# A change to a kernel

A Trainium2 kernel in Tile for eight cores. Each change is traced through the code before it is run; then its result is given, and at the end why.

## The inputs

From the reference program:

~~~python
kernel_name = 'mk_prb_d1_jaxref_r4_5e4d83'
~~~

The reference program's inputs, by name, type and shape, before any split over the cores:

~~~text
L0_attn_x: bfloat16 [2, 1024, 512]
L0_attn_Wq: bfloat16 [512, 512]
L0_attn_Wk: bfloat16 [512, 512]
L0_attn_Wv: bfloat16 [512, 512]
L0_attn_Wg: bfloat16 [512, 512]
L0_attn_Wo: bfloat16 [512, 512]
L0_attn_gamma: bfloat16 [512]
L0_attn_beta: bfloat16 [512]
L0_ffn_up_kernel: bfloat16 [512, 2048]
L0_ffn_up_bias: bfloat16 [2048]
L0_ffn_down_kernel: bfloat16 [2048, 512]
L0_ffn_down_bias: bfloat16 [512]
~~~

## The kernel

This version passes the check below. Lines that stand in the diff are not repeated here, as marked.

~~~python
import concourse.bass as bass
import concourse.tile as tile
from concourse import mybir
BF = mybir.dt.bfloat16
F32 = mybir.dt.float32
I16 = mybir.dt.int16
A = mybir.AluOpType
ACT = mybir.ActivationFunctionType
X = mybir.AxisListType.X
D = 512
EPS = 1e-5
_CORES8 = ("core_a", "core_b", "hbm")
def input_shard_spec():
    head = (("core_b", "hbm"), None)
    return {
        "L0_attn_Wq": head,
        "L0_attn_Wk": head,
        "L0_attn_Wv": head,
        "L0_attn_Wg": head,
        "L0_ffn_up_kernel": (None, _CORES8),
        "L0_ffn_down_kernel": (_CORES8, None),
    }
def kernel(tc: tile.TileContext, ins: dict, outs: list) -> None:
    nc = tc.nc
    x = ins["L0_attn_x"]
    out = outs[0]
    V, S, P, T = nc.vector, nc.scalar, nc.gpsimd, nc.tensor
    with (
# ... lines 29 to 35 stand in the diff
        wup = mk([128, 8, 1024], BF, "wup")
        wdn = mk([128, 8, 1024], BF, "wdn")
        yr = mk([128, 8, 128], BF, "yr")
        gath = mk([128, 8, 2, 512], BF, "gath")
# ... lines 40 to 78 stand in the diff
            P.affine_select(out=ident[:], in_=ident[:], compare_op=A.not_equal, fill=1.0, base=0,
                            pattern=[[-1, 128]], channel_multiplier=1)
            L = mk([128, 4, 32], BF, "Lmat")
            Lc = mk([128, 4, 32], BF, "Lc")
            P.memset(L[:], 1.0)
            P.affine_select(out=L[:], in_=L[:], compare_op=A.is_ge, fill=0.0, base=0,
                            pattern=[[32, 4], [1, 32]], channel_multiplier=-1)
            P.affine_select(out=L[:], in_=L[:], compare_op=A.is_ge, fill=0.0, base=-16,
                            pattern=[[-32, 4], [0, 32]], channel_multiplier=1)
            P.affine_select(out=L[:], in_=L[:], compare_op=A.is_ge, fill=0.0, base=31,
                            pattern=[[32, 4], [0, 32]], channel_multiplier=-1)
            P.memset(Lc[:], -1.0)
            P.affine_select(out=Lc[:], in_=Lc[:], compare_op=A.is_gt, fill=0.0, base=0,
                            pattern=[[-32, 4], [-1, 32]], channel_multiplier=1)
            P.affine_select(out=Lc[:], in_=Lc[:], compare_op=A.is_ge, fill=0.0, base=15,
                            pattern=[[32, 4], [0, 32]], channel_multiplier=-1)
            P.affine_select(out=Lc[:], in_=Lc[:], compare_op=A.is_ge, fill=0.0, base=0,
                            pattern=[[-32, 4], [0, 32]], channel_multiplier=1)
            P.tensor_tensor(out=L[:], in0=L[:], in1=Lc[:], op=A.add)
            H = mk([128, 8], BF, "Hmat")
            P.memset(H[:], 1.0)
            P.affine_select(out=H[:], in_=H[:], compare_op=A.is_ge, fill=0.0, base=0,
                            pattern=[[-16, 8]], channel_multiplier=1)
            P.affine_select(out=H[:], in_=H[:], compare_op=A.is_ge, fill=0.0, base=15,
                            pattern=[[16, 8]], channel_multiplier=-1)
            cm = mk([128, 4, 32], I16, "cmask")
            P.memset(cm[:], 1)
            cmask = mk([128, 8, 32], I16, "cmask8")
            for g in range(4):
                P.affine_select(out=cm[32 * g:32 * g + 32, 0, :], in_=cm[32 * g:32 * g + 32, 0, :],
                                compare_op=A.is_ge, fill=0, base=0, pattern=[[1, 32]], channel_multiplier=-1)
            V.tensor_copy(cmask[:], cm[:, 0:1, :].to_broadcast([128, 8, 32]))
            onesm = mk([128, 128], BF, "onesm")
            P.memset(onesm[:], 1.0)
            Asb = []
            for h in range(4):
# ... lines 115 to 137 stand in the diff
                                op0=A.bitwise_or)
                V.tensor_scalar(out=pe[:], in0=pe[:], scalar1=1.0, scalar2=96.0, op0=A.max, op1=A.mult)
# ... lines 140 to 407 stand in the diff
~~~

## The check

Each version is built for the chip and then run in the instruction-level simulator with its race detector on. The run must end, and the outputs must be finite and agree with the reference within bounds. A version can fail by a data race, a semaphore race, a deadlock, NaN or inf, wrong values, a read of memory that it has not written, or a refusal by the build. The simulator fills memory that was never written with NaN and refuses most reads of bytes that still belong to an earlier tile. Tile gives a tile its slot at its first write; tiles of one tag take their slots in the order in which the code first writes them, while other ready work may be reordered; a deadlock over slots is found when the kernel is built.

## Change 1, to the kernel above

~~~diff
--- before.py
+++ after.py
@@ -29,7 +29,6 @@
         tc.sbuf_pool(name="sb", bufs=1) as sb,
         tc.psum_pool(name="pm", bufs=2) as pm,
         tc.psum_pool(name="pt", bufs=2) as pt,
-        tc.psum_pool(name="pg", bufs=4) as pg,
     ):
         def mk(shape, dt, name):
             return sb.tile(shape, dt, name=name)
@@ -40,39 +39,37 @@
         with tc.collective(
             replica_groups=[list(range(8))],
             shared_outs=[wup[:], wdn[:], yr[:], gath[:]],
-            sems=5,
+            sems=6,
         ) as cc:
             pid = nc.sync.partition_id()
             bidx = nc.sync.snap(pid // 4)
             up_n = mk([128, 4, 256], BF, "up_n")
             dn_n = mk([128, 2, 512], BF, "dn_n")
             nc.scalar.dma_start(out=up_n[:], in_=ins["L0_ffn_up_kernel"].rearrange("(k p) f -> p k f", p=128))
-            xb = mk([128, 8, 512], BF, "xb")
-            for hh in range(2):
-                nc.sync.dma_start(
-                    out=xb[:, 4 * hh:4 * hh + 4, :],
-                    in_=x[bass.ds(bidx, 1), 512 * hh:512 * hh + 512, :].rearrange("o (n p) d -> p (o n) d", p=128),
-                )
-            nc.scalar.dma_start(out=dn_n[:], in_=ins["L0_ffn_down_kernel"].rearrange("(k p) f -> p k f", p=128))
             wn = []
             for nm in ("q", "k", "v", "g"):
                 w = mk([128, 512], BF, "wn_" + nm)
                 nc.scalar.dma_start(out=w[:], in_=ins["L0_attn_W" + nm][:, :])
                 wn.append(w)
+            xb = mk([128, 8, 512], BF, "xb")
+            for hh in range(4):
+                nc.sync.dma_start(
+                    out=xb[:, 2 * hh:2 * hh + 2, :],
+                    in_=x[bass.ds(bidx, 1), 256 * hh:256 * hh + 256, :].rearrange("o (n p) d -> p (o n) d", p=128),
+                )
+            nc.sync.dma_start(out=dn_n[:], in_=ins["L0_ffn_down_kernel"].rearrange("(k p) f -> p k f", p=128))
             xo = mk([128, 2, 512], BF, "xo")
             nc.sync.dma_start(
                 out=xo[:], in_=x[:, bass.ds(pid * 128, 128), :].rearrange("b p d -> p b d"))
+            ubr = mk([8, 256], BF, "ubr")
+            gbr = mk([8, 128], BF, "gbr")
+            cb = mk([3, 512], BF, "cb")
+            nc.sync.dma_start(out=ubr[:], in_=ins["L0_ffn_up_bias"].rearrange("(r f) -> r f", r=8))
+            nc.sync.dma_start(out=gbr[0:4, :], in_=ins["L0_attn_gamma"].rearrange("(r f) -> r f", r=4))
+            nc.sync.dma_start(out=gbr[4:8, :], in_=ins["L0_attn_beta"].rearrange("(r f) -> r f", r=4))
+            nc.sync.dma_start(out=cb[2:3, :], in_=ins["L0_ffn_down_bias"].rearrange("(r f) -> r f", r=1))
             wo_n = mk([128, 4, 512], BF, "wo_n")
             nc.sync.dma_start(out=wo_n[:], in_=ins["L0_attn_Wo"].rearrange("(k p) f -> p k f", p=128))
-            gam = mk([128, 512], BF, "gam")
-            bet = mk([128, 512], BF, "bet")
-            dbi = mk([128, 512], BF, "dbi")
-            nc.sync.dma_start(out=gam[:], in_=ins["L0_attn_gamma"][:].partition_broadcast(128))
-            nc.sync.dma_start(out=bet[:], in_=ins["L0_attn_beta"][:].partition_broadcast(128))
-            nc.sync.dma_start(out=dbi[:], in_=ins["L0_ffn_down_bias"][:].partition_broadcast(128))
-            ubi = mk([128, 16], BF, "ubi")
-            with nc.allow_non_contiguous_dma(reason="small bias"):
-                nc.sync.dma_start(out=ubi[:], in_=ins["L0_ffn_up_bias"].rearrange("(t p) -> p t", p=128))
             nc.scalar.preload_act_table_set("natural_log_exp_and_others")
             ident = mk([128, 128], BF, "ident")
             P.memset(ident[:], 0.0)
@@ -115,23 +112,31 @@
                 a = mk([128, 8, 32], BF, f"A{h}")
                 P.memset(a[:], 0.0)
                 Asb.append(a)
-            def quant(wt, tag):
-                am = mk([128, 32], F32, tag + "am")
-                V.tensor_reduce(out=am[:], in_=wt[:].rearrange("p j b -> p b j"), axis=X, op=A.max,
-                                apply_absolute_value=True)
-                ab = mk([128, 32], BF, tag + "ab")
+            nhalf = mk([128, 2], F32, "nhalf")
+            P.memset(nhalf[:], -0.5)
+            sel = mk([3, 128], BF, "sel")
+            P.memset(sel[:], 1.0)
+            P.memset(sel[0:1, :], 0.0)
+            nmu = mk([3, 256], BF, "nmu")
+            P.memset(nmu[:], 0.0)
+            def quant(pq, wt, G, B, tag):
+                am = mk([128, G, B], F32, tag + "am")
+                V.tensor_reduce(out=am[:], in_=pq, axis=X, op=A.max, apply_absolute_value=True)
+                ab = mk([128, G, B], BF, tag + "ab")
                 V.tensor_scalar(out=ab[:], in0=am[:], scalar1=1e-30, scalar2=None, op0=A.max)
-                sc4 = mk([128, 32], BF, tag + "sc4")
+                sc4 = mk([128, G, B], BF, tag + "sc4")
                 V.tensor_scalar(out=sc4[:].bitcast(I16), in0=ab[:].bitcast(I16), scalar1=0x7F80, scalar2=None,
                                 op0=A.bitwise_and)
-                sc = mk([128, 32], BF, tag + "sc")
+                sc = mk([128, G, B], BF, tag + "sc")
                 V.tensor_scalar(out=sc[:], in0=sc4[:], scalar1=0.25, scalar2=None, op0=A.mult)
-                inv = mk([128, 32], BF, tag + "inv")
+                inv = mk([128, G, B], BF, tag + "inv")
                 V.tensor_scalar(out=inv[:].bitcast(I16), in0=sc4[:].bitcast(I16), scalar1=-1, scalar2=0x7F00 + 0x100,
                                 op0=A.mult, op1=A.add)
-                xs = mk([128, 32, 32], BF, tag + "xs")
-                V.tensor_tensor(out=xs[:], in0=wt[:], in1=inv[:].unsqueeze(1).to_broadcast([128, 32, 32]), op=A.mult)
-                pe = mk([128, 32, 32], BF, tag + "pe")
+                def over_rows(t):
+                    return t[:].unsqueeze(2).to_broadcast([128, G, 32, B])
+                xs = mk([128, G, 32, B], BF, tag + "xs")
+                V.tensor_tensor(out=xs[:], in0=wt[:], in1=over_rows(inv), op=A.mult)
+                pe = mk([128, G, 32, B], BF, tag + "pe")
                 V.tensor_scalar(out=pe[:].bitcast(I16), in0=xs[:].bitcast(I16), scalar1=0x7F80, scalar2=None,
                                 op0=A.bitwise_and)
                 V.tensor_scalar(out=xs[:].bitcast(I16), in0=xs[:].bitcast(I16), scalar1=1, scalar2=None,
@@ -140,268 +145,300 @@
                 V.tensor_tensor(out=xs[:], in0=xs[:], in1=pe[:], op=A.add)
                 V.tensor_tensor(out=xs[:], in0=xs[:], in1=pe[:], op=A.subtract)
                 V.tensor_scalar(out=xs[:], in0=xs[:], scalar1=6.0, scalar2=-6.0, op0=A.min, op1=A.max)
-                qf = mk([128, 32, 32], BF, tag + "qf")
-                V.tensor_tensor(out=qf[:].rearrange("p b j -> p j b"), in0=xs[:],
-                                in1=sc[:].unsqueeze(1).to_broadcast([128, 32, 32]), op=A.mult)
+                qf = mk([128, 1024], BF, tag + "qf")
+                V.tensor_tensor(out=qf[:].rearrange("p (g j b) -> p g j b", g=G, j=32), in0=xs[:],
+                                in1=over_rows(sc), op=A.mult)
                 return qf
-            p_up = pt.tile([128, 2, 4, 128], BF, name="p_up", tag="tr")
-            for nh in range(2):
-                for kt in range(4):
-                    T.transpose(p_up[:, nh, kt, :], up_n[:, kt, 128 * nh:128 * nh + 128], ident[:])
-            wt_up = mk([128, 32, 32], BF, "wt_up")
-            S.copy(out=wt_up[:].rearrange("p j b -> p b j"), in_=p_up[:].rearrange("p h k (b j) -> p (h k b) j", j=32))
-            q_up = quant(wt_up, "u")
-            pb_up = pt.tile([128, 4, 256], BF, name="pb_up", tag="tr")
-            for kt in range(4):
+            def quant_up():
+                p_up = pt.tile([128, 2, 512], BF, name="p_up", tag="tr")
                 for nh in range(2):
-                    b0 = nh * 16 + kt * 4
-                    T.transpose(pb_up[:, kt, 128 * nh:128 * nh + 128],
-                                q_up[:, b0:b0 + 4, :].rearrange("p b j -> p (b j)"), ident[:])
-            upq = mk([128, 1024], BF, "upq")
-            S.copy(out=upq[:], in_=pb_up[:].rearrange("p a b -> p (a b)"))
-            inc_u = cc.remote_dma_broadcast_einops(wup[:], upq[:], remote_sem=cc.sems[0], repeat="R p c -> S p R c")
-            cc.wait_inc(cc.sems[0], inc_u, acquire=[wup[:]])
-            p_dn = pt.tile([128, 4, 2, 128], BF, name="p_dn", tag="tr")
-            for dq in range(4):
-                for fh in range(2):
-                    T.transpose(p_dn[:, dq, fh, :], dn_n[:, fh, 128 * dq:128 * dq + 128], ident[:])
-            wt_dn = mk([128, 32, 32], BF, "wt_dn")
-            S.copy(out=wt_dn[:].rearrange("p j b -> p b j"), in_=p_dn[:].rearrange("p q h (b j) -> p (q h b) j", j=32))
-            q_dn = quant(wt_dn, "d")
-            pb_dn = pt.tile([128, 2, 512], BF, name="pb_dn", tag="tr")
-            for fh in range(2):
+                    for kt in range(4):
+                        T.transpose(p_up[:, nh, 128 * kt:128 * kt + 128], up_n[:, kt, 128 * nh:128 * nh + 128], ident[:])
+                wt = mk([128, 2, 32, 16], BF, "wt_up")
+                src = p_up[:].rearrange("p g (b j) -> p g b j", j=32)
+                for g in range(2):
+                    S.copy(out=wt[:, g].rearrange("p j b -> p b j"), in_=src[:, g])
+                qf = quant(src, wt, 2, 16, "u")
+                pb = pt.tile([128, 4, 256], BF, name="pb_up", tag="tr")
+                for i in range(4):
+                    for nh in range(2):
+                        T.transpose(pb[:, i, 128 * nh:128 * nh + 128], qf[:, 512 * nh + 128 * i:512 * nh + 128 * i + 128],
+                                    ident[:])
+                upq = mk([128, 4, 32, 8], BF, "upq")
+                pbv = pb[:].rearrange("p i (b j) -> p i j b", j=32)
+                for i in range(4):
+                    S.copy(out=upq[:, i], in_=pbv[:, i])
+                return cc.remote_dma_broadcast_einops(
+                    wup[:], upq[:].rearrange("p i j b -> p (i j b)"), remote_sem=cc.sems[0], repeat="R p c -> S p R c")
+            def quant_dn():
+                p_dn = pt.tile([128, 4, 256], BF, name="p_dn", tag="tr")
                 for dq in range(4):
-                    b0 = dq * 8 + fh * 4
-                    T.transpose(pb_dn[:, fh, 128 * dq:128 * dq + 128],
-                                q_dn[:, b0:b0 + 4, :].rearrange("p b j -> p (b j)"), ident[:])
-            dnq = mk([128, 1024], BF, "dnq")
-            S.copy(out=dnq[:], in_=pb_dn[:].rearrange("p a b -> p (a b)"))
-            inc_d = cc.remote_dma_broadcast_einops(wdn[:], dnq[:], remote_sem=cc.sems[1], repeat="R p c -> S p R c")
-            cc.wait_inc(cc.sems[1], inc_d, acquire=[wdn[:]])
+                    for fh in range(2):
+                        T.transpose(p_dn[:, dq, 128 * fh:128 * fh + 128], dn_n[:, fh, 128 * dq:128 * dq + 128], ident[:])
+                wt = mk([128, 4, 32, 8], BF, "wt_dn")
+                src = p_dn[:].rearrange("p g (b j) -> p g b j", j=32)
+                for g in range(4):
+                    S.copy(out=wt[:, g].rearrange("p j b -> p b j"), in_=src[:, g])
+                qf = quant(src, wt, 4, 8, "d")
+                pb = pt.tile([128, 2, 512], BF, name="pb_dn", tag="tr")
+                for i in range(2):
+                    for dq in range(4):
+                        T.transpose(pb[:, i, 128 * dq:128 * dq + 128], qf[:, 256 * dq + 128 * i:256 * dq + 128 * i + 128],
+                                    ident[:])
+                dnq = mk([128, 1024], BF, "dnq")
+                S.copy(out=dnq[:], in_=pb[:].rearrange("p a b -> p (a b)"))
+                return cc.remote_dma_broadcast_einops(wdn[:], dnq[:], remote_sem=cc.sems[1], repeat="R p c -> S p R c")
             wT = mk([128, 4, 4, 128], BF, "wT")
-            for i in range(4):
-                junk = mk([128, 512], BF, f"junk{i}")
-                sm = mk([128, 1], F32, f"wsum{i}")
-                S.activation(out=junk[:], in_=wn[i][:], func=ACT.Copy, accum_out=sm[:])
-                nm = mk([128, 1], F32, f"wnm{i}")
-                P.tensor_scalar(out=nm[:], in0=sm[:], scalar1=-1.0 / D, scalar2=None, op0=A.mult)
-                wc = mk([128, 512], BF, f"wc{i}")
-                S.activation(out=wc[:], in_=wn[i][:], func=ACT.Identity, bias=nm[:])
-                p_w = pt.tile([128, 4, 128], BF, name="p_w", tag="tr")
-                for kt in range(4):
-                    T.transpose(p_w[:, kt, :], wc[:, 128 * kt:128 * kt + 128], ident[:])
-                S.copy(out=wT[:, :, i, :], in_=p_w[:])
+            with tc.psum_pool(name="pw", bufs=4) as pw:
+                for i in (3, 2, 0, 1):
+                    junk = mk([128, 512], BF, f"junk{i}")
+                    sm = mk([128, 1], F32, f"wsum{i}")
+                    S.activation(out=junk[:], in_=wn[i][:], func=ACT.Copy, accum_out=sm[:])
+                    nm = mk([128, 128], BF, f"wnm{i}")
+                    P.tensor_scalar(out=nm[:], in0=sm[:].to_broadcast([128, 128]), scalar1=-1.0 / D, scalar2=None,
+                                    op0=A.mult)
+                    p_w = pw.tile([128, 4, 128], F32, name="p_w", tag="w")
+                    for kt in range(4):
+                        T.matmul(p_w[:, kt, :], lhsT=wn[i][:, 128 * kt:128 * kt + 128], rhs=ident[:], start=True, stop=False)
+                        T.matmul(p_w[:, kt, :], lhsT=nm[:], rhs=ident[:], start=False, stop=True)
+                    S.copy(out=wT[:, :, i, :], in_=p_w[:])
+            inc_u = quant_up()
             mv = mk([128, 8, 2], F32, "mv")
             xT = mk([128, 4, 1024], BF, "xT")
-            for n in range(8):
-                st = mk([128, 6], F32, f"st{n}")
-                V.bn_stats(out=st[:], in_=xb[:, n, :])
-                V.bn_aggr(out=mv[:, n, :], in_=st[:])
-                p_x = pt.tile([128, 4, 128], BF, name="p_x", tag="tr")
-                for kt in range(4):
-                    T.transpose(p_x[:, kt, :], xb[:, n, 128 * kt:128 * kt + 128], ident[:])
-                if n % 2 == 0:
-                    V.tensor_copy(xT[:, :, 128 * n:128 * n + 128], p_x[:])
-                else:
-                    S.copy(out=xT[:, :, 128 * n:128 * n + 128], in_=p_x[:])
+            def stats(src, dst, tag):
+                st = mk([128, 6], F32, "st" + tag)
+                V.bn_stats(out=st[:], in_=src)
+                V.bn_aggr(out=dst, in_=st[:])
             def rsqrt(outp, var_ap, n, tag):
                 lv = mk([128, n], F32, tag + "lv")
                 ve = mk([128, n], F32, tag + "ve")
                 V.tensor_scalar(out=ve[:], in0=var_ap, scalar1=EPS, scalar2=None, op0=A.add)
                 S.activation(out=lv[:], in_=ve[:], func=ACT.Ln)
-                S.activation(out=outp, in_=lv[:], func=ACT.Exp, scale=-0.5)
-            rs = mk([128, 8], F32, "rs")
-            rsqrt(rs[:], mv[:, :, 1], 8, "x")
-            nrs = mk([128, 8], F32, "nrs")
-            V.tensor_scalar(out=nrs[:], in0=rs[:], scalar1=-1.0, scalar2=None, op0=A.mult)
-            rs2 = mk([128, 8], F32, "rs2")
-            V.tensor_tensor(out=rs2[:], in0=rs[:], in1=rs[:], op=A.mult)
-            mvo = mk([128, 2, 2], F32, "mvo")
-            for t in range(2):
-                st = mk([128, 6], F32, f"sto{t}")
-                V.bn_stats(out=st[:], in_=xo[:, t, :])
-                V.bn_aggr(out=mvo[:, t, :], in_=st[:])
-            rso = mk([128, 2], F32, "rso")
-            rsqrt(rso[:], mvo[:, :, 1], 2, "xo")
-            xnT = mk([128, 4, 256], BF, "xnT")
-            xpb = mk([128, 2, 512], F32, "xpb")
-            for t in range(2):
-                xn = mk([128, 512], BF, f"xn{t}")
-                V.tensor_scalar(out=xn[:], in0=xo[:, t, :], scalar1=mvo[:, t, 0:1], scalar2=rso[:, t:t + 1],
-                                op0=A.subtract, op1=A.mult)
+                return S.activation(out=outp, in_=lv[:], func=ACT.Exp, scale=-0.5)
+            def load_xT(n):
                 p_x = pt.tile([128, 4, 128], BF, name="p_x", tag="tr")
                 for kt in range(4):
-                    T.transpose(p_x[:, kt, :], xn[:, 128 * kt:128 * kt + 128], ident[:])
-                V.tensor_copy(xnT[:, :, 128 * t:128 * t + 128], p_x[:])
-                P.tensor_tensor(out=xpb[:, t, :], in0=xo[:, t, :], in1=dbi[:], op=A.add)
+                    T.transpose(p_x[:, kt, :], xb[:, n, 128 * kt:128 * kt + 128], ident[:])
+                if n % 2:
+                    V.tensor_copy(xT[:, :, 128 * n:128 * n + 128], p_x[:])
+                else:
+                    S.copy(out=xT[:, :, 128 * n:128 * n + 128], in_=p_x[:])
+            rs = mk([128, 8], F32, "rs")
+            nrs = mk([128, 8], F32, "nrs")
+            rs2 = mk([128, 8], F32, "rs2")
             vt = mk([128, 8, 128], BF, "vt")
             ez = mk([128, 8, 128], F32, "ez")
-            for n in range(8):
-                p_vg = pm.tile([128, 256], F32, name="p_vg", tag="mm")
-                for kt in range(4):
-                    T.matmul(p_vg[:], lhsT=xT[:, kt, 128 * n:128 * n + 128],
-                             rhs=wT[:, kt, 2:4, :].rearrange("p a b -> p (a b)"), start=kt == 0, stop=kt == 3)
-                V.tensor_scalar(out=vt[:, n, :], in0=p_vg[:, 0:128], scalar1=rs2[:, n:n + 1], scalar2=32.0 ** -0.5,
-                                op0=A.mult, op1=A.mult)
-                S.activation(out=ez[:, n, :], in_=p_vg[:, 128:256], func=ACT.Exp, scale=nrs[:, n:n + 1])
-            V.tensor_scalar(out=ez[:], in0=ez[:], scalar1=1e18, scalar2=None, op0=A.min)
             gt = mk([128, 8, 128], BF, "gt")
-            S.activation(out=gt[:], in_=ez[:], func=ACT.Ln, bias=1.0)
             ep = mk([128, 1024], BF, "ep")
             en = mk([128, 1024], BF, "en")
+            q1 = mk([128, 1024], BF, "q1")
+            k1 = mk([128, 1024], BF, "k1")
+            kt_ = mk([128, 8, 128], BF, "k1t")
+            hs = mk([128, 64], F32, "hs")
+            last_exp = None
+            for n in range(8):
+                load_xT(n)
             for hf in range(2):
+                sl = slice(512 * hf, 512 * hf + 512)
+                n4 = slice(4 * hf, 4 * hf + 4)
+                for n in range(4 * hf, 4 * hf + 4):
+                    stats(xb[:, n, :], mv[:, n, :], str(n))
+                rsqrt(rs[:, n4], mv[:, n4, 1], 4, f"x{hf}")
+                V.tensor_scalar(out=nrs[:, n4], in0=rs[:, n4], scalar1=-1.0, scalar2=None, op0=A.mult)
+                V.scalar_tensor_tensor(out=rs2[:, n4], in0=rs[:, n4], scalar=32.0 ** -0.5, in1=rs[:, n4],
+                                       op0=A.mult, op1=A.mult)
+                for n in range(4 * hf, 4 * hf + 4):
+                    p_vg = pm.tile([128, 256], F32, name="p_vg", tag="mm")
+                    for kt in range(4):
+                        T.matmul(p_vg[:], lhsT=xT[:, kt, 128 * n:128 * n + 128],
+                                 rhs=wT[:, kt, 2:4, :].rearrange("p a b -> p (a b)"), start=kt == 0, stop=kt == 3)
+                    S.activation(out=ez[:, n, :], in_=p_vg[:, 128:256], func=ACT.Exp, scale=nrs[:, n:n + 1])
+                    if n % 2:
+                        S.activation(out=vt[:, n, :], in_=p_vg[:, 0:128], func=ACT.Copy, scale=rs2[:, n:n + 1])
+                    else:
+                        V.tensor_scalar(out=vt[:, n, :], in0=p_vg[:, 0:128], scalar1=rs2[:, n:n + 1], scalar2=None,
+                                        op0=A.mult)
+                V.tensor_scalar(out=ez[:, n4, :], in0=ez[:, n4, :], scalar1=1e18, scalar2=None, op0=A.min)
+                S.activation(out=gt[:, n4, :], in_=ez[:, n4, :], func=ACT.Ln, bias=1.0)
                 p_b = pm.tile([128, 512], F32, name="p_b", tag="mm")
                 for i in range(4):
+                    T.matmul(p_b[:, 128 * i:128 * i + 128], lhsT=gt[:, 4 * hf + i, :],
+                             rhs=L[:].rearrange("p a b -> p (a b)"), start=True, stop=True)
+                S.activation(out=en[:, sl], in_=p_b[:], func=ACT.Exp, scale=1.0)
+                last_exp = S.activation(out=ep[:, sl], in_=p_b[:], func=ACT.Exp, scale=-1.0)
+                p_h = pm.tile([128, 4, 8], F32, name="p_h", tag="mm")
+                for i in range(4):
+                    T.matmul(p_h[:, i, :], lhsT=gt[:, 4 * hf + i, :], rhs=H[:], start=True, stop=True)
+                V.tensor_copy(hs[:, 32 * hf:32 * hf + 32], p_h[:].rearrange("p a b -> p (a b)"))
+                for i, (dst, e) in ((1, (k1, en)), (0, (q1, ep))):
+                    p_qk = pm.tile([128, 512], F32, name="p_qk", tag="mm")
+                    for kt in range(4):
+                        T.matmul(p_qk[:], lhsT=wT[:, kt, i, :], rhs=xT[:, kt, sl], start=kt == 0, stop=kt == 3)
+                    V.scalar_tensor_tensor(out=dst[:, sl], in0=e[:, sl], scalar=1e30, in1=p_qk[:],
+                                           op0=A.min, op1=A.mult)
+                p_kt = pt.tile([128, 4, 128], BF, name="p_kt", tag="tr")
+                for i in range(4):
                     n = 4 * hf + i
-                    T.matmul(p_b[:, 128 * i:128 * i + 128], lhsT=gt[:, n, :], rhs=L[:].rearrange("p a b -> p (a b)"),
-                             start=True, stop=True)
-                sl = slice(512 * hf, 512 * hf + 512)
-                S.activation(out=ep[:, sl], in_=p_b[:], func=ACT.Exp, scale=-1.0)
-                S.activation(out=en[:, sl], in_=p_b[:], func=ACT.Exp, scale=1.0)
-            V.tensor_scalar(out=ep[:], in0=ep[:], scalar1=1e30, scalar2=None, op0=A.min)
-            V.tensor_scalar(out=en[:], in0=en[:], scalar1=1e30, scalar2=None, op0=A.min)
-            p_h = pm.tile([128, 8, 8], F32, name="p_h", tag="mm")
-            for n in range(8):
-                T.matmul(p_h[:, n, :], lhsT=gt[:, n, :], rhs=H[:], start=True, stop=True)
-            hs = mk([128, 64], F32, "hs")
-            V.tensor_copy(hs[:], p_h[:].rearrange("p a b -> p (a b)"))
+                    T.transpose(p_kt[:, i, :], k1[:, 128 * n:128 * n + 128], ident[:])
+                S.copy(out=kt_[:, n4, :], in_=p_kt[:])
             dd = mk([128, 32], F32, "dd")
             V.memset(dd[:], 0.0)
             hv = hs[:].rearrange("p (c t) -> p c t", t=2)
             ds = mk([128, 31], F32, "dsum")
             V.tensor_tensor(out=ds[:], in0=hv[:, 0:31, 1], in1=hv[:, 1:32, 0], op=A.add)
-            S.activation(out=dd[:, 0:31], in_=ds[:], func=ACT.Exp, scale=-1.0)
+            last_exp = S.activation(out=dd[:, 0:31], in_=ds[:], func=ACT.Exp, scale=-1.0)
             dfull = mk([128, 32, 32], F32, "dfull")
             P.tensor_copy(dfull[:], dd[:].unsqueeze(1).to_broadcast([128, 32, 32]))
-            q1 = mk([128, 1024], BF, "q1")
-            k1 = mk([128, 1024], BF, "k1")
-            for hf in range(2):
-                sl = slice(512 * hf, 512 * hf + 512)
-                for i, (dst, e) in enumerate(((q1, ep), (k1, en))):
-                    p_qk = pm.tile([128, 512], F32, name="p_qk", tag="mm")
-                    for kt in range(4):
-                        T.matmul(p_qk[:], lhsT=wT[:, kt, i, :], rhs=xT[:, kt, sl], start=kt == 0, stop=kt == 3)
-                    V.tensor_tensor(out=dst[:, sl], in0=p_qk[:], in1=e[:, sl], op=A.mult)
-            p_kt = pt.tile([128, 8, 128], BF, name="p_kt", tag="tr")
-            for n in range(8):
-                T.transpose(p_kt[:, n, :], k1[:, 128 * n:128 * n + 128], ident[:])
-            kt_ = mk([128, 8, 128], BF, "k1t")
-            S.copy(out=kt_[:], in_=p_kt[:])
-            pA = [pg.tile([128, 8, 32], F32, name=f"pA{h}", tag="gla") for h in range(4)]
-            for c in range(32):
-                n, s = c // 4, c % 4
+            mvo = mk([128, 2, 2], F32, "mvo")
+            for t in range(2):
+                stats(xo[:, t, :], mvo[:, t, :], f"o{t}")
+            rso = mk([128, 2], F32, "rso")
+            veo = mk([128, 2], F32, "veo")
+            V.tensor_scalar(out=veo[:], in0=mvo[:, :, 1], scalar1=EPS, scalar2=None, op0=A.add)
+            P.tensor_tensor(out=rso[:], in0=veo[:], in1=nhalf[:], op=A.pow)
+            nmo = mk([128, 2], F32, "nmo")
+            V.scalar_tensor_tensor(out=nmo[:], in0=mvo[:, :, 0], scalar=-1.0, in1=rso[:], op0=A.mult, op1=A.mult)
+            xnT = mk([128, 4, 256], BF, "xnT")
+            for t in range(2):
+                xn = mk([128, 32, 16], BF, f"xn{t}")
+                S.activation(out=xn[:], in_=xo[:, t, :].rearrange("p (b j) -> p j b", j=32), func=ACT.Identity,
+                             scale=rso[:, t:t + 1], bias=nmo[:, t:t + 1])
+                p_x = pt.tile([128, 4, 128], BF, name="p_x", tag="tr")
+                for i in range(4):
+                    T.transpose(p_x[:, i, :], xn[:, 8 * i:8 * i + 8, :].rearrange("p a b -> p (a b)"), ident[:])
+                V.tensor_copy(xnT[:, :, 128 * t:128 * t + 128], p_x[:])
+            r2 = mk([128, 2], F32, "r2")
+            P.tensor_tensor(out=r2[:], in0=rso[:], in1=rso[:], op=A.mult)
+            inc_d = quant_dn()
+            with tc.psum_pool(name="pg", bufs=1) as pg:
+                GL = pg.tile([128, 4, 2, 8, 32], F32, name="GL")
+                for c in range(32):
+                    n, s = c // 4, c % 4
+                    for h in range(4):
+                        hp = slice(32 * h, 32 * h + 32)
+                        cs = slice(32 * c, 32 * c + 32)
+                        T.matmul(GL[32 * s:32 * s + 32, h, 0, n, :], lhsT=k1[hp, cs], rhs=q1[hp, cs],
+                                 start=True, stop=True)
+                for c in range(32):
+                    n, s = c // 4, c % 4
+                    sp = slice(32 * s, 32 * s + 32)
+                    for h in range(4):
+                        hp = slice(32 * h, 32 * h + 32)
+                        T.matmul(GL[hp, s, 1, n, :], lhsT=kt_[sp, n, hp], rhs=vt[sp, n, hp], start=True, stop=True)
+                M = mk([128, 32, 8, 4], F32, "Msb")
+                for q in range(4):
+                    if q % 2:
+                        V.tensor_copy(M[:, :, :, q].rearrange("p v n -> p n v"), GL[:, q, 1])
+                    else:
+                        S.copy(out=M[:, :, :, q].rearrange("p v n -> p n v"), in_=GL[:, q, 1])
+                Tst = mk([128, 32, 32], BF, "Tst")
+                V.tensor_tensor_scan(out=Tst[:].rearrange("p a b -> p (a b)"),
+                                     data0=M[:].rearrange("p a b c -> p (a b c)"),
+                                     data1=dfull[:].rearrange("p a b -> p (a b)"), initial=0.0, op0=A.add, op1=A.mult)
                 for h in range(4):
-                    hp = slice(32 * h, 32 * h + 32)
+                    V.copy_predicated(Asb[h][:], cmask[:], GL[:, h, 0])
+                for c in range(32):
+                    n, s = c // 4, c % 4
+                    sp = slice(32 * s, 32 * s + 32)
+                    for h in range(4):
+                        hp = slice(32 * h, 32 * h + 32)
+                        T.matmul(GL[hp, s, 0, n, :], lhsT=vt[sp, n, hp], rhs=Asb[h][sp, n, :], start=n == 0, stop=False)
+                for c in range(1, 32):
+                    n, s = c // 4, c % 4
                     cs = slice(32 * c, 32 * c + 32)
-                    T.matmul(pA[h][32 * s:32 * s + 32, n, :], lhsT=k1[hp, cs], rhs=q1[hp, cs], start=True, stop=True)
-            for h in range(4):
-                V.copy_predicated(Asb[h][:], cmask[:], pA[h][:])
-            pM = [pg.tile([128, 8, 32], F32, name=f"pM{s}", tag="gla") for s in range(4)]
-            for c in range(32):
-                n, s = c // 4, c % 4
-                sp = slice(32 * s, 32 * s + 32)
-                for h in range(4):
-                    hp = slice(32 * h, 32 * h + 32)
-                    T.matmul(pM[s][hp, n, :], lhsT=kt_[sp, n, hp], rhs=vt[sp, n, hp], start=True, stop=True)
-            M = mk([128, 32, 8, 4], F32, "Msb")
-            for s in range(4):
-                S.copy(out=M[:, :, :, s].rearrange("p v n -> p n v"), in_=pM[s][:])
-            Tst = mk([128, 32, 32], BF, "Tst")
-            V.tensor_tensor_scan(out=Tst[:].rearrange("p a b -> p (a b)"), data0=M[:].rearrange("p a b c -> p (a b c)"),
-                                 data1=dfull[:].rearrange("p a b -> p (a b)"), initial=0.0, op0=A.add, op1=A.mult)
-            Tc = mk([128, 32, 32], BF, "Tc")
-            P.tensor_copy(Tc[:].rearrange("p c v -> p v c"), Tst[:])
-            pY = [pg.tile([128, 8, 32], F32, name=f"pY{s}", tag="gla") for s in range(4)]
-            for c in range(32):
-                n, s = c // 4, c % 4
-                sp = slice(32 * s, 32 * s + 32)
-                for h in range(4):
-                    hp = slice(32 * h, 32 * h + 32)
-                    T.matmul(pY[s][hp, n, :], lhsT=vt[sp, n, hp], rhs=Asb[h][sp, n, :], start=True, stop=True)
-            yi = mk([128, 8, 4, 32], F32, "yi")
-            for s in range(4):
-                S.copy(out=yi[:, :, s, :], in_=pY[s][:])
-            y = mk([128, 1024], BF, "y")
-            V.tensor_copy(y[:, 0:32], yi[:, 0, 0, :])
-            pI = [pg.tile([128, 512], F32, name=f"pI{i}", tag="gla") for i in range(2)]
-            for c in range(1, 32):
-                cs = slice(32 * c, 32 * c + 32)
-                ps = slice(32 * (c % 16), 32 * (c % 16) + 32)
-                for h in range(4):
-                    hp = slice(32 * h, 32 * h + 32)
-                    T.matmul(pI[c // 16][hp, ps], lhsT=Tc[hp, c - 1, :], rhs=q1[hp, cs], start=True, stop=True)
-            yf = yi[:].rearrange("p a b c -> p (a b c)")
-            V.tensor_tensor(out=y[:, 32:512], in0=pI[0][:, 32:512], in1=yf[:, 32:512], op=A.add)
-            V.tensor_tensor(out=y[:, 512:1024], in0=pI[1][:], in1=yf[:, 512:1024], op=A.add)
-            inc_y = cc.remote_dma_broadcast_einops(yr[:], y[:], remote_sem=cc.sems[2], rearrange="R p (S t) -> S p R t")
-            cc.wait_inc(cc.sems[2], inc_y, acquire=[yr[:]])
+                    for h in range(4):
+                        hp = slice(32 * h, 32 * h + 32)
+                        T.matmul(GL[hp, s, 0, n, :], lhsT=Tst[hp, :, c - 1], rhs=q1[hp, cs], start=False, stop=n == 7)
+                y = mk([128, 8, 4, 32], BF, "y")
+                for s in range(4):
+                    if s % 2:
+                        V.tensor_copy(y[:, :, s, :], GL[:, s, 0])
+                    else:
+                        S.copy(out=y[:, :, s, :], in_=GL[:, s, 0])
+            inc_y = cc.remote_dma_broadcast_einops(yr[:], y[:].rearrange("p n s t -> p (n s t)"),
+                                                   remote_sem=cc.sems[2], rearrange="R p (S t) -> S p R t")
+            p_g = pt.tile([128, 24], BF, name="p_g", tag="tr")
+            ubp = mk([8, 32, 8], BF, "ubp")
+            V.tensor_copy(ubp[:], ubr[:].rearrange("p (b j) -> p j b", j=32))
+            for fh in range(2):
+                T.transpose(p_g[:, 8 * fh:8 * fh + 8], ubp[:, 16 * fh:16 * fh + 16, :].rearrange("p a b -> p (a b)"),
+                            ident[0:8, 0:8])
+            T.transpose(p_g[:, 16:24], gbr[:], ident[0:8, 0:8])
+            ub = mk([128, 16], F32, "ub")
+            V.tensor_copy(ub[:], p_g[:, 0:16])
+            gf = mk([128, 4], F32, "gf")
+            V.tensor_copy(gf[:], p_g[:, 16:20])
+            gb = mk([128, 4, 2], BF, "gb")
+            V.tensor_copy(gb[:].rearrange("p c t -> p t c"), p_g[:, 16:24].rearrange("p (t c) -> p t c", t=2))
             woT = mk([128, 4, 512], BF, "woT")
-            bw = mk([128, 4], F32, "bw")
+            wgT = mk([128, 4, 512], BF, "wgT")
             for ot in range(4):
-                g = mk([128, 512], BF, f"wog{ot}")
-                P.tensor_tensor(out=g[:], in0=wo_n[:, ot, :], in1=gam[:], op=A.mult)
-                gb = mk([128, 512], BF, f"wob{ot}")
-                P.tensor_tensor(out=gb[:], in0=wo_n[:, ot, :], in1=bet[:], op=A.mult)
-                junk = mk([128, 512], BF, f"junkb{ot}")
-                S.activation(out=junk[:], in_=gb[:], func=ACT.Copy, accum_out=bw[:, ot:ot + 1])
-                sm = mk([128, 1], F32, f"wosum{ot}")
-                S.activation(out=junk[:], in_=g[:], func=ACT.Copy, accum_out=sm[:])
-                nm = mk([128, 1], F32, f"wonm{ot}")
-                P.tensor_scalar(out=nm[:], in0=sm[:], scalar1=-1.0 / D, scalar2=None, op0=A.mult)
-                P.tensor_scalar(out=g[:], in0=g[:], scalar1=nm[:, 0:1], scalar2=None, op0=A.add)
-                p_w = pt.tile([128, 4, 128], BF, name="p_w", tag="tr")
+                p_w = pt.tile([128, 4, 128], BF, name="p_wo", tag="tr")
                 for ct in range(4):
-                    T.transpose(p_w[:, ct, :], g[:, 128 * ct:128 * ct + 128], ident[:])
-                V.tensor_copy(woT[:, :, 128 * ot:128 * ot + 128], p_w[:])
-            dg = mk([128, 4, 128], BF, "dg")
-            for ot in range(4):
-                V.tensor_scalar(out=dg[:, ot, :], in0=ident[:], scalar1=bw[:, ot:ot + 1], scalar2=None, op0=A.mult)
-            ub = mk([128, 16], F32, "ub")
-            V.tensor_copy(ub[:], ubi[:])
-            hT = mk([128, 16, 256], BF, "hT")
-            for ft in range(16):
-                p_u = pm.tile([128, 256], F32, name="p_u", tag="mm")
-                r, hf = ft // 2, ft % 2
-                for kt in range(4):
-                    o = kt * 256 + hf * 128
-                    T.matmul(p_u[:], lhsT=wup[:, r, o:o + 128], rhs=xnT[:, kt, :], start=kt == 0, stop=kt == 3)
-                S.activation(out=hT[:, ft, :], in_=p_u[:], func=ACT.Gelu_apprx_tanh, bias=ub[:, ft:ft + 1])
-            ysq = mk([128, 8, 128], BF, "ysq")
-            P.tensor_tensor(out=ysq[:], in0=yr[:], in1=yr[:], op=A.mult)
-            att = mk([128, 2, 512], F32, "att")
-            for t in range(2):
-                p_s = pm.tile([128, 2], F32, name="p_s", tag="mm")
-                for j in range(4):
-                    T.matmul(p_s[:, 0:1], lhsT=yr[:, 4 * t + j, :], rhs=onesm[:, 0:1], start=j == 0, stop=j == 3)
-                for j in range(4):
-                    T.matmul(p_s[:, 1:2], lhsT=ysq[:, 4 * t + j, :], rhs=onesm[:, 0:1], start=j == 0, stop=j == 3)
-                ms = mk([128, 2], F32, f"ms{t}")
+                    T.transpose(p_w[:, ct, :], wo_n[:, ot, 128 * ct:128 * ct + 128], ident[:])
+                S.copy(out=woT[:, :, 128 * ot:128 * ot + 128], in_=p_w[:])
+            for ct in range(4):
+                V.tensor_scalar(out=wgT[:, ct, :], in0=woT[:, ct, :], scalar1=gf[:, ct:ct + 1], scalar2=None, op0=A.mult)
+            p_c = pm.tile([2, 512], F32, name="p_c", tag="mm")
+            for ct in range(4):
+                T.matmul(p_c[:], lhsT=gb[:, ct, :], rhs=woT[:, ct, :], start=ct == 0, stop=ct == 3)
+            V.tensor_copy(cb[0:2, :], p_c[:])
+            with tc.psum_pool(name="po", bufs=1) as po:
+                cc.wait_inc(cc.sems[0], inc_u, acquire=[wup[:]])
+                hT = mk([128, 16, 256], BF, "hT")
+                with tc.issue_after(last_exp.ins):
+                    for r in range(8):
+                        for fh in range(2):
+                            p_u = pm.tile([128, 256], F32, name="p_u", tag="mm")
+                            for i in range(4):
+                                o = i * 256 + fh * 128
+                                T.matmul(p_u[:], lhsT=wup[:, r, o:o + 128], rhs=xnT[:, i, :], start=i == 0, stop=i == 3)
+                            S.activation(out=hT[:, 2 * r + fh, :], in_=p_u[:], func=ACT.Gelu_apprx_tanh,
+                                         bias=ub[:, 8 * fh + r:8 * fh + r + 1])
+                cc.wait_inc(cc.sems[2], inc_y, acquire=[yr[:]])
+                ysq = mk([128, 8, 128], BF, "ysq")
+                V.tensor_tensor(out=ysq[:], in0=yr[:], in1=yr[:], op=A.mult)
+                p_m = pt.tile([1, 256], F32, name="p_m", tag="tr")
+                p_s = pt.tile([128, 2, 2], F32, name="p_s", tag="tr")
+                for t in range(2):
+                    for j in range(4):
+                        T.matmul(p_m[:, 128 * t:128 * t + 128], lhsT=onesm[:, 0:1], rhs=yr[:, 4 * t + j, :],
+                                 start=j == 0, stop=j == 3)
+                    for k, src in enumerate((yr, ysq)):
+                        for j in range(4):
+                            T.matmul(p_s[:, k, t:t + 1], lhsT=src[:, 4 * t + j, :], rhs=onesm[:, 0:1],
+                                     start=j == 0, stop=j == 3)
+                V.tensor_scalar(out=nmu[0:1, :], in0=p_m[:], scalar1=-1.0 / D, scalar2=None, op0=A.mult)
+                ms = mk([128, 2, 2], F32, "ms")
                 V.tensor_scalar(out=ms[:], in0=p_s[:], scalar1=1.0 / D, scalar2=None, op0=A.mult)
-                var = mk([128, 1], F32, f"var{t}")
-                m2 = mk([128, 1], F32, f"m2{t}")
-                V.tensor_tensor(out=m2[:], in0=ms[:, 0:1], in1=ms[:, 0:1], op=A.mult)
-                V.tensor_tensor(out=var[:], in0=ms[:, 1:2], in1=m2[:], op=A.subtract)
-                r2 = mk([128, 1], F32, f"r2{t}")
-                V.tensor_tensor(out=r2[:], in0=rso[:, t:t + 1], in1=rso[:, t:t + 1], op=A.mult)
+                var = mk([128, 2], F32, "var")
+                V.tensor_tensor(out=var[:], in0=ms[:, 0, :], in1=ms[:, 0, :], op=A.mult)
+                V.tensor_tensor(out=var[:], in0=ms[:, 1, :], in1=var[:], op=A.subtract)
                 V.tensor_tensor(out=var[:], in0=var[:], in1=r2[:], op=A.mult)
-                ry = mk([128, 1], F32, f"ry{t}")
-                rsqrt(ry[:], var[:], 1, f"y{t}")
-                V.tensor_tensor(out=ry[:], in0=ry[:], in1=rso[:, t:t + 1], op=A.mult)
-                p_o = pg.tile([128, 512], F32, name=f"p_o{t}", tag="gla")
-                for j in range(4):
-                    T.matmul(p_o[:], lhsT=yr[:, 4 * t + j, :], rhs=woT[:, j, :], start=j == 0, stop=j == 3)
-                V.scalar_tensor_tensor(out=att[:, t, :], in0=p_o[:], scalar=ry[:, 0:1], in1=xpb[:, t, :],
-                                       op0=A.mult, op1=A.add)
-            res = mk([128, 2, 512], BF, "res")
-            for t in range(2):
-                p_d = pg.tile([128, 512], F32, name=f"p_d{t}", tag="gla")
-                T.matmul(p_d[:], lhsT=onesm[:], rhs=dg[:].rearrange("p a b -> p (a b)"), start=True, stop=False)
-                for ft in range(16):
-                    r, hf = ft // 2, ft % 2
-                    T.matmul(p_d[:], lhsT=hT[:, ft, 128 * t:128 * t + 128], rhs=wdn[:, r, 512 * hf:512 * hf + 512],
-                             start=False, stop=ft == 15)
-                V.tensor_tensor(out=res[:, t, :], in0=p_d[:], in1=att[:, t, :], op=A.add)
-                inc_o = cc.remote_dma_broadcast_einops(gath[:, :, t, :], res[:, t, :], remote_sem=cc.sems[3 + t],
-                                                       repeat="R p c -> S p R c")
-                cc.wait_inc(cc.sems[3 + t], inc_o, acquire=[gath[:, :, t, :]])
-                nc.sync.dma_start(out=out[t, :, :].rearrange("(r p) d -> p r d", p=128), in_=gath[:, :, t, :])
+                V.tensor_scalar(out=var[:], in0=var[:], scalar1=EPS, scalar2=None, op0=A.add)
+                ry = mk([128, 2], F32, "ry")
+                P.tensor_tensor(out=ry[:], in0=var[:], in1=nhalf[:], op=A.pow)
+                V.tensor_tensor(out=ry[:], in0=ry[:], in1=rso[:], op=A.mult)
+                att = mk([128, 2, 512], F32, "att")
+                for t in range(2):
+                    p_o = po.tile([128, 512], F32, name=f"p_o{t}", tag=f"po{t}")
+                    for j in range(4):
+                        T.matmul(p_o[:], lhsT=yr[:, 4 * t + j, :], rhs=wgT[:, j, :], start=j == 0, stop=False)
+                    T.matmul(p_o[:], lhsT=nmu[:, 128 * t:128 * t + 128], rhs=cb[:], start=False, stop=True)
+                    V.scalar_tensor_tensor(out=att[:, t, :], in0=p_o[:], scalar=ry[:, t:t + 1], in1=xo[:, t, :],
+                                           op0=A.mult, op1=A.add)
+                cc.wait_inc(cc.sems[1], inc_d, acquire=[wdn[:]])
+                res = mk([128, 2, 512], BF, "res")
+                for k, (t, c0, c1) in enumerate(((0, 0, 512), (1, 0, 256), (1, 256, 512))):
+                    p_d = po.tile([128, c1 - c0], F32, name=f"p_d{k}", tag=("pd0", "pd1", "po0")[k])
+                    T.matmul(p_d[:], lhsT=sel[:], rhs=cb[:, c0:c1], start=True, stop=False)
+                    for r in range(8):
+                        for fh in range(2):
+                            T.matmul(p_d[:], lhsT=hT[:, 2 * r + fh, 128 * t:128 * t + 128],
+                                     rhs=wdn[:, r, 512 * fh + c0:512 * fh + c1], start=False, stop=r == 7 and fh == 1)
+                    V.tensor_tensor(out=res[:, t, c0:c1], in0=p_d[:], in1=att[:, t, c0:c1], op=A.add)
+                    inc_o = cc.remote_dma_broadcast_einops(gath[:, :, t, c0:c1], res[:, t, c0:c1],
+                                                           remote_sem=cc.sems[3 + k], repeat="R p c -> S p R c")
+                    cc.wait_inc(cc.sems[3 + k], inc_o, acquire=[gath[:, :, t, c0:c1]])
+                    nc.sync.dma_start(out=out[t, :, c0:c1].rearrange("(r p) d -> p r d", p=128),
+                                      in_=gath[:, :, t, c0:c1])
~~~

### Trace

1. Hunks in order.
 - Pools: the outer `pg` (4 banks) goes. `pw`, `pg` and `po` are opened and closed later.
 - Loads: `sems=6`; `xb` comes in four DMAs, `dn_n` moves to sync, new `ubr`, `gbr`, `cb`; `gam`, `bet`, `dbi`, `ubi` go.
 - Quantiser: shapes become `[128, G, 32, B]`, and `nhalf`, `sel`, `nmu` are new.
 - Weights: the `wT` centring moves into F32 matmuls in `pw`. The waits on `sems[0]` and `sems[1]` move away from their sends.
 - Attention: two halves; one tile `GL` replaces `pA`, `pM`, `pY`, `pI`; `Tc` and `yi` go.
 - Tail: gamma and beta are applied through `wgT`, `cb`, `nmu`, `sel`; `p_d` has three pieces on `sems[3..5]`.

2. PSUM banks. `pm` takes 2 and `pt` takes 2. `pw` has 4 buffers of [128,4,128] F32, which is 2048 bytes each. `GL` is 4*2*8*32*4 = 8192 bytes, 4 banks. `po` has tags `po0`, `po1`, `pd0`, `pd1`: 4 banks. The three pools follow one another, so the total is 8 of 8. `p_d2` takes `po0`, freed by the `att` operation for t=0, which does not depend on `p_d2`.

3. Removed names. `dbi`, `gam`, `bet`, `ubi`, `xpb`, `dg` and `bw` have no surviving reader in the diff. New names: `cb[2:3]` is written by DMA and `cb[0:2]` by `V.tensor_copy(cb[0:2, :], p_c[:])`, before `p_o` and `p_d`. `nmu` is zeroed whole and row 0 is then overwritten. `gbr` is filled by rows 0:4 and 4:8. Nothing is read unwritten.

4. Does the permutation of the up weight agree on both sides? `p_up` holds d = (b16, j32) per f. `qf` is flat (g,j,b), so slice `512*nh+128*i` has j in 8i..8i+7 and 16 values of b. `xn` uses `"p (b j) -> p j b", j=32` and transposes `xn[:, 8 * i:8 * i + 8, :]`, the same order. The output f = (b8, j32) is reordered to (j,b) by `upq`; `fh` takes j 16fh..16fh+15. The bias `ubp` uses the same order and lands in `ub[:, 8*fh+r]`, read as `8 * fh + r`. Consistent for r=0, 3 and 7.

5. Down weight: per dq, `qf` has 256 columns in (j32,b8) order; slice i has j 16i..16i+15. Its partition is jl*8+b, equal to the partition of `hT[:, 2*r+fh]`. `wdn[:, r, 512*fh+c0 : 512*fh+c1]` picks that half. Blocks of 32 along f keep one scale, since `over_rows(inv)` broadcasts [G,1,B] over j.

6. `p_w`: each kt does start=True, then start=False on the same columns, before the next start clears the bank's bits. The first gives wn[m,k] and the second gives nm[m] through `ident`. `nm` is 128 equal columns of minus the mean, so it is the correct centring. In `p_s`, the four groups per t-pair run one after another, so a later start cannot disturb an unfinished sum.

7. Algebra of the tail. `cb` rows are gamma·Wo, beta·Wo, down bias. `p_o` = yr·wgT − mu·row0, with nmu rows 1 and 2 zero. `sel` = (0,1,1) adds the other two rows in `p_d`. `att` = p_o*ry + xo. `ry` = (var*rso²+EPS)^-0.5 * rso, as before. The argument of the pow is positive barring rounding below −EPS, a risk that the old Ln form also had. GpSimd's operands `var`, `nhalf`, `ry` lie in SBUF; the Trainium skill does not say which ALU ops that engine takes in a tensor-tensor operation, so `A.pow` there stays a small doubt.

8. `GL` first phase: scores go to `GL[32*s.., h, 0, n]` from rows hp, so bank h gets only row tile h. The M products go to `GL[hp, s, 1, n]` from rows sp, so bank s gets only row tile s. For any bank b the row tile is b in both, so no two row tiles meet. M is copied out, and the scores go through `copy_predicated` with one PSUM input.

9. Second phase: are the accumulate bits right? Intra uses `start=n == 0`. For bank 1, quadrant h: c=1 starts and clears the whole bank × quadrant. c=5 (n=1) through c=29 (n=7) find clear bits and overwrite. The inter pass, c=1..31 with start=False, finds them set and adds. c=0 has no inter term, which is correct because no state precedes it. The start clears half 1's bits too, but not its data, as the Trainium skill's PSUM page states, and half 1 gets no later accumulation. Could the scheduler put n=1 before n=0? For fixed (s,h) both write the same bank of the one tile `GL`, and Tile gives two such TensorE instructions queue order, so n=0 stays ahead.

10. Second phase: row tiles. Intra in (bank s, quadrant h) comes from row tile s; inter `lhsT=Tst[hp, :, c - 1]` comes from row tile h. For s≠h, two row tiles write one bank × quadrant. The Trainium skill's PSUM page says such writes must not coincide, and queue order alone does not prevent overlap across row tiles. How close are they? Bank 1 is last written by intra at c=29; eight matmuls (c=30, c=31) follow before inter c=1, h=0. Bank 3: intra c=31, then eight inter matmuls (c=1, 2), then c=3. Bank 2 has c=31 and c=1 between. So no adjacent pair meets in one bank × quadrant at the turn. Within the inter pass row tile h always writes quadrant h, so different row tiles stay in different quadrants. The separation is by distance, not by a wait, so a simulator tracking this strictly could object; the order of the accumulated data itself follows the PE queue, where matmuls start and complete in program order.

11. State: `M` is (v,n,q), so c = 4n+q is contiguous and `dfull` is (v,c) with `dd[:,31]` = 0, which resets each v. `Tst[hp, :, c-1]` is [k, v] with a step of 32, replacing the transposing copy `Tc`. The partitions match `q1[hp, cs]`.

12. Halves: `rs[:, n4]`, `nrs` and `rs2` are written before their half's uses. `rs2` already carries 32^-0.5, so dropping scalar2 in `vt` is right. `hs` gets 32 columns per half. The 1e30 clamp moves into `scalar_tensor_tensor`, min then multiply, with one PSUM input. `kt_` halves cover n 0..7.

13. Semaphores: `sems[0]`, `[1]` and `[2]` are used once each; `3 + k` gives 3, 4, 5, within 6. `gath` pieces (0,0:512), (1,0:256), (1,256:512) are disjoint and each output DMA follows its own acquire. No send of up, down or y depends on the waits on `sems[0]`, `[1]` and `[2]`, so moving the waits later cannot make a cross-core circle.

14. Slots of `tr`: `p_m` and `p_s` are held together, which is 2 of 2, and `p_wo` was released by its copy to `woT` before them. In `quant`, `src` is read by the reduce and the copies and then released, so `pb` has room. `issue_after(last_exp.ins)` points at an Exp that depends on no Gelu. No cycle.

15. Weighing: layouts, bits, slots and semaphores close. The riskiest new access is the inter matmul into `GL[hp, s, 0, n, :]` from row tile h over intra data from row tile s; it closes on `for c in range(1, 32)` putting at least eight matmuls between reuses, with in-order completion. The remaining doubts are that bank rule and the GpSimd pow. A pass is forecast.

Verdict before the run: it passes the check (chance of passing: 73 in 100).

### Result

The version failed with a data race.

~~~text
concourse.bass_interp.WorkerRaceCondition: Worker process crashed during simulation: 1 (exit code 1), 3 (exit code 1), 6 (exit code 1), 7 (exit code 1)
Worker 1 raised bass_rust.PsumBankConflict: PSUM bank conflict (core 0): PE WRITE(GL_610) and the earlier PE WRITE(GL_610) both use PSUM bank 5, partitions 0-31, and nothing orders them: the earlier instruction is PE instruction #1104 and engine PE is only synchronized with PE instructions through #848. PSUM collision: two Tensor Engine matmuls from different row tiles (stationary operands at SBUF partitions 32 and 0, tiling mode 32x32) write the same PSUM bank quadrant (partitions 0-31 and 0-31) without ordering. The PE array runs different row tiles of one tiling mode concurrently; on trn2 t [cut]
Prior Instruction I-994 :  PE Matmult out=[dt.float32@GL_610_set+736:[[2048, 32], [1, 32]]] in=[dt.bfloat16@A0_171_set+8416:[[256, 32], [1, 32]], dt.bfloat16@vt_304_set+33664:[[1024, 32], [1, 32]]] start_tensor_calc=False stop_tensor_calc=False tile_size=(32, 32) tile_position=(32, 0) ldweights=False  layer=timed_kernel
Current Instruction I-1006 :  PE Matmult out=[dt.float32@GL_610_set+512:[[2048, 32], [1, 32]]] in=[dt.bfloat16@q1_309_set+32:[[1024, 32], [1, 32]], dt.bfloat16@Tst_872_set:[[1024, 32], [32, 32]]] start_tensor_calc=False stop_tensor_calc=False tile_size=(32, 32) tile_position=(0, 0) ldweights=False  layer=timed_kernel
Prior Instruction Traceback:
File "kernel.py", line 345, in kernel
T.matmul(GL[hp, s, 0, n, :], lhsT=vt[sp, n, hp], rhs=Asb[h][sp, n, :], start=n == 0, stop=False)
Current Instruction Traceback:
File "kernel.py", line 351, in kernel
T.matmul(
~~~

## Trying a fix

Step 10 found this overlap but trusted distance. I-994 is intra row tile 32, I-1006 inter row tile 0, both in bank 5, partitions 0-31; PE is synchronized only through #848. A copy of each bank between the passes supplies the wait and keeps the PSUM sum.

~~~diff
--- before.py
+++ after.py
@@ -344,4 +344,7 @@
                         hp = slice(32 * h, 32 * h + 32)
                         T.matmul(GL[hp, s, 0, n, :], lhsT=vt[sp, n, hp], rhs=Asb[h][sp, n, :], start=n == 0, stop=False)
+                y = mk([128, 8, 4, 32], BF, "y")
+                for s in range(4):
+                    V.tensor_copy(y[:, :, s, :], GL[:, s, 0])
                 for c in range(1, 32):
                     n, s = c // 4, c % 4
@@ -350,5 +353,4 @@
                         hp = slice(32 * h, 32 * h + 32)
                         T.matmul(GL[hp, s, 0, n, :], lhsT=Tst[hp, :, c - 1], rhs=q1[hp, cs], start=False, stop=n == 7)
-                y = mk([128, 8, 4, 32], BF, "y")
                 for s in range(4):
                     if s % 2:
~~~

Each Vector copy waits for the intra writes of its bank, and the first inter write there waits for the copy, so row tiles s and h are ordered. The copies leave data and written-bits alone; `y` is overwritten at the end, so no space is added. The new risk is a read between start=True and the final stop, besides faults in the tail that the crash may have hidden. Chance of passing: 77 in 100.

The patched version stopped with an error in the simulator.

~~~text
concourse.bass_interp.WorkerFailure: Worker process crashed during simulation: 2 (exit code 1), 4 (exit code 1)
Worker 2 raised RuntimeError: Attempt to read from psum tensor GL_610 but that data is in the middle of an accumulation group.
(The other workers' errors are in this exception's `raised`, and on stderr.)
~~~

### A second try, on top of the first

The first cause stands, but the patch fell short, because the wait was bought with a read inside an open group. Worker 2 refuses a read of GL_610 in the middle of an accumulation group. The intra matmul opens with `start=n == 0` and has `stop=False` for every n; only the inter matmul with `stop=n == 7` ends it, and the added copies stand between. Order needs the read, and the read needs finished groups. So each intra product becomes a group of its own and is kept in F32 in `yi`; each inter product is its own group too. The sum then moves to Vector. For c=0 there is no inter product: `GL` still holds the intra one there, so only `yi` is taken.

~~~diff
--- before.py
+++ after.py
@@ -343,8 +343,10 @@
                     for h in range(4):
                         hp = slice(32 * h, 32 * h + 32)
-                        T.matmul(GL[hp, s, 0, n, :], lhsT=vt[sp, n, hp], rhs=Asb[h][sp, n, :], start=n == 0, stop=False)
+                        T.matmul(GL[hp, s, 0, n, :], lhsT=vt[sp, n, hp], rhs=Asb[h][sp, n, :], start=True, stop=True)
                 y = mk([128, 8, 4, 32], BF, "y")
+                yi = mk([128, 8, 4, 32], F32, "yi")
                 for s in range(4):
-                    V.tensor_copy(y[:, :, s, :], GL[:, s, 0])
+                    V.tensor_copy(yi[:, :, s, :], GL[:, s, 0])
+                V.tensor_copy(y[:, 0, 0, :], yi[:, 0, 0, :])
                 for c in range(1, 32):
                     n, s = c // 4, c % 4
@@ -352,10 +354,8 @@
                     for h in range(4):
                         hp = slice(32 * h, 32 * h + 32)
-                        T.matmul(GL[hp, s, 0, n, :], lhsT=Tst[hp, :, c - 1], rhs=q1[hp, cs], start=False, stop=n == 7)
+                        T.matmul(GL[hp, s, 0, n, :], lhsT=Tst[hp, :, c - 1], rhs=q1[hp, cs], start=True, stop=True)
                 for s in range(4):
-                    if s % 2:
-                        V.tensor_copy(y[:, :, s, :], GL[:, s, 0])
-                    else:
-                        S.copy(out=y[:, :, s, :], in_=GL[:, s, 0])
+                    n0 = 1 if s == 0 else 0
+                    V.tensor_tensor(out=y[:, n0:8, s, :], in0=GL[:, s, 0, n0:8, :], in1=yi[:, n0:8, s, :], op=A.add)
             inc_y = cc.remote_dma_broadcast_einops(yr[:], y[:].rearrange("p n s t -> p (n s t)"),
                                                    remote_sem=cc.sems[2], rearrange="R p (S t) -> S p R t")
~~~

Every group is closed before a read, and the copy of bank s still stands between its intra and inter writes. The clears touch bits, not data, and nothing accumulates any more. `yi` adds 4096 bytes per partition, which likely fits. Each add has one PSUM input. What remains is a fault in the tail, which no run has shown to be sound, such as the pow or the `po` tiles. Chance of passing: 80 in 100.

The patched version passed the check.

The passing run confirms that the copies to `yi` and the closed groups meet both refusals: a cure in this check; the patched version was not run on a chip. It gives up summing the passes in `GL` and sharing the last copies with Scalar. "Nothing accumulates any more" holds for `GL` alone: `p_o` and `p_d` still accumulate. "Order needs the read" is too strong: it needs a completed wait or an explicit drain, and a read of the bank is one way to get the wait.

## Why change 1 failed

The first rule is the Trainium skill's, on its PSUM page: writes from different row tiles into one bank × quadrant may not coincide, and software must keep them apart. Before the change the two passes had separate tiles of tag "gla": the slots for `pI` came free only after `S.copy(out=yi[:, :, s, :], in_=pY[s][:])`.

The second refusal has a narrower rule. The simulator refuses a read in the middle of an accumulation group, while the same page says that hardware allows a synchronised one. The message names no instruction; the added copies are the first reads that the code makes of an open group. So the first try's wait was sound for the row tiles, and its read was what the check would not take.

On a chip, measured collisions give error 1004 at four or more columns (here 32). Whether eleven matmuls apart still overlap is not settled by that page; not run.

The trace in hindsight. Step 10 reached the cause and dismissed it. It conceded "The separation is by distance, not by a wait", and step 15 closed on "at least eight matmuls between reuses, with in-order completion". Completion order does not keep concurrent row tiles apart: the Trainium skill's TensorE page has them starting about 4 ns apart. The search for an "adjacent pair" tested the wrong thing; the question was which wait stands between the two loops. The printed loops hold none that covers the intra writes: the inter pass waits for `Tst`, which does not depend on them.

The count of at least eight holds as a lower bound. Eight matmuls lie between the last h of c=29 and the first h of inter c=1, which write different quadrants; for one h in both, eleven lie between.

The `A.pow` that step 7 doubted stands unchanged in the patched version, which the build and simulator accepted.

To carry over. When a change merges PSUM tiles so that two matmul passes of one tiling mode write one bank × quadrant, work out the row tile of each pass from its operands' start partitions; where they differ, look for a completed wait or an explicit drain between the passes, not for distance in the queue. Where that wait comes from a read of data in an accumulation group, this simulator also wants that group closed before it.
